# A change to a kernel

A Trainium2 kernel in raw Bass. Each change is traced through the code before it is run; then its result is given, and at the end why.

## The inputs

From the reference program:

~~~python
kernel_name = 'mk_xattn_ffn_d2_seqx_r4_66ac8f'
~~~

The reference program's inputs, by name, type and shape:

~~~text
x: float32 [2, 1024, 256]
ctx_1024: float32 [2, 64, 256]
L0_xattn_W_q: float32 [256, 256]
L0_xattn_W_k: float32 [256, 256]
L0_xattn_W_v: float32 [256, 256]
L0_xattn_W_fc: float32 [256, 256]
L0_ffn_gate_w: float32 [8, 256]
L0_ffn_experts_gate_up: float32 [8, 704, 256]
L0_ffn_experts_down: float32 [8, 256, 352]
L0_ffn_shared_gate_w: float32 [704, 256]
L0_ffn_shared_up_w: float32 [704, 256]
L0_ffn_shared_down_w: float32 [256, 704]
L0_ffn_shared_expert_gate_w: float32 [1, 256]
L1_xattn_Wq: float32 [256, 256]
L1_xattn_bq: float32 [256]
L1_xattn_Wk: float32 [256, 256]
L1_xattn_bk: float32 [256]
L1_xattn_Wv: float32 [256, 256]
L1_xattn_bv: float32 [256]
L1_xattn_Wo: float32 [256, 256]
L1_xattn_bo: float32 [256]
L1_ffn_Wr: float32 [8, 256]
L1_ffn_A: float32 [8, 64, 256]
L1_ffn_Bw: float32 [8, 256, 64]
~~~

## The kernel

This version passes the check below. Parts that the changes do not touch are left out, as marked.

~~~python
import concourse.bass as bass
from concourse import mybir
from contextlib import ExitStack
F32 = mybir.dt.float32
I32 = mybir.dt.int32
ALU = mybir.AluOpType
ACT = mybir.ActivationFunctionType
AX = mybir.AxisListType
ds = bass.ds
P = 128
B, S, D = 2, 1024, 256
NT = B * S // P
TB = NT // B
KD = D // P
UT = 2
UN = UT * P
NU = NT // UT
H, DH, SK = 16, 16, 64
HH = H // 2
E, I = 8, 352
# ... lines 21 to 27 left out
NB = 40
SLOTS = NB * P
R = 64
# ... lines 31 to 33 left out
def wait(engine, sem, value):
    if isinstance(value, int) and value <= 0:
        return
    engine.wait_ge(sem, value)
def tile0(i, b):
    return 2 * i + TB * b
def over_units(engine, unit):
    for b in range(B):
        unit(0, b, True, False)
    with engine.Fori(1, NU // 2 - 1) as i:
        for b in range(B):
            unit(i, b, False, False)
    for b in range(B):
        unit(NU // 2 - 1, b, False, True)
def over_pairs(engine, n, pair):
    pair(0)
    with engine.Fori(1, n) as i:
        pair(i)
class LayerNorm:
    def __init__(self, nc, ctx, name, mem):
        self.nc, self.mem = nc, mem
        self.stats_done = ctx.enter_context(nc.semaphore(name + "_stats_done"))
        self.mean_done = ctx.enter_context(nc.semaphore(name + "_mean_done"))
        self.var_ready = ctx.enter_context(nc.semaphore(name + "_var_ready"))
        self.rstd_ready = ctx.enter_context(nc.semaphore(name + "_rstd_ready"))
        self.xn_ready = ctx.enter_context(nc.semaphore(name + "_xn_ready"))
    def carry_wait(self, n):
        self.nc.vector.memset(self.mem["carry"][:, n:n + 1], 0.0)
    def stats(self, dve, x, i, b):
        u, m, nc = 2 * i + b, self.mem, self.nc
        for t in range(UT):
            nc.vector.bn_stats(m["stats"][:, b, t, :], x[:, ds(tile0(i, b) + t, 1), :]).then_inc(self.stats_done, 1)
        wait(dve, self.stats_done, UT * u + UT)
        self.carry_wait(0)
# ... lines 68 to 85 stand in the diff
    v_ready = ctx.enter_context(nc.semaphore(name + "_v_ready"))
    vb_zero = ctx.enter_context(nc.semaphore(name + "_vb_zero"))
# ... lines 88 to 90 left out
    with nc.Block() as block:
        @block.tensor
        def _(pe):
# ... lines 94 to 107 left out
        def _(act):
            act.wait_ge(kT_ready, 1)
            for hf in range(KD):
                if bk is None:
                    nc.scalar.activation(mem["kT"][:, hf, :], psK[:, hf, :], ACT.Copy).then_inc(kT_sb, 1)
                else:
                    nc.scalar.activation(mem["kT"][:, hf, :], psK[:, hf, :], ACT.Identity,
                                         bias=bk[:, hf:hf + 1]).then_inc(kT_sb, 1)
        @block.vector
        def _(dve):
# ... lines 118 to 130 left out
            for b in range(B):
                for hf in range(KD):
                    nc.vector.tensor_tensor(
                        kb[b][:, hf, :].rearrange("p (h k) -> p h k", h=HH),
                        mem["kT"][:, hf, b * SK:(b + 1) * SK].unsqueeze(1).to_broadcast([P, HH, SK]),
                        mem["head_of_row"][:, :].unsqueeze(2).to_broadcast([P, HH, SK]), ALU.mult).then_inc(kv_done, 1)
                    n += 1
            dve.wait_ge(kv_done, n)
def attention(nc, ctx, name, mem, psum, x, wq, wo, kb, vb, bq, bo, x_ready, x_count, combine=None):
    sem = lambda n: ctx.enter_context(nc.semaphore(f"{name}_{n}"))
    ln = LayerNorm(nc, ctx, name, mem)
    xt_ready, xT_ready, q_ready, qT_ready = sem("xt_ready"), sem("xT_ready"), sem("q_ready"), sem("qT_ready")
# ... lines 143 to 152 left out
    psW = psum[7][:, :].rearrange("p (t n) -> p t n", t=UT)
    xn, xT, qT, pw, pT, oT = mem["xn"], mem["xT"], mem["qT"], mem["pw"], mem["pT"], mem["oT"]
    pairs = NU // 2
# ... lines 156 to 164 stand in the diff
    with nc.Block() as block:
        @block.tensor
        def _(pe):
            def transpose_x(i, b):
                u = 2 * i + b
                wait(pe, ln.xn_ready, UT * u + UT)
                wait(pe, xT_ready, u)
                for t in range(UT):
                    for k in range(KD):
                        last = nc.tensor.transpose(psXT[:, k, t * P:(t + 1) * P], xn[:, b, t, k * P:(k + 1) * P],
                                                   mem["ident"][:, :])
                last.then_inc(xt_ready, 1)
            def project_q(i, b):
                u = 2 * i + b
                wait(pe, xT_ready, u + 1)
                wait(pe, qT_ready, KD * u)
                for hf in range(KD):
                    for k in range(KD):
                        last = nc.tensor.matmul(psQ[:, hf, :], wq[:, k, hf * P:(hf + 1) * P], xT[:, b, k, :],
                                                start=(k == 0), stop=(k == KD - 1))
                last.then_inc(q_ready, 1)
# ... lines 186 to 192 left out
            def transpose_p(i, b, s):
                u = 2 * i + b
                wait(pe, pn_ready, 4 * u + s + 1)
                wait(pe, pT_ready, 4 * u + s - 1)
                for j in range(4):
                    last = nc.tensor.transpose(psT[s % 2][:, j * P:(j + 1) * P], pw[:, s, j * P:(j + 1) * P],
                                               mem["ident"][:, :])
                last.then_inc(t_ready, 1)
# ... lines 201 to 210 left out
            def project_o(i, b):
                u = 2 * i + b
                wait(pe, oT_ready, u + 1)
                wait(pe, resid_done, u)
                for t in range(UT):
                    for k in range(KD):
# ... lines 217 to 240 stand in the diff
                project_o(pairs - 1, 1)
# ... lines 242 to 247 stand in the diff
                wait(act, q_ready, u - 1)
                nc.scalar.activation(xT[:, b, :, :], psXT[:, :, :], ACT.Copy).then_inc(xT_ready, 1)
            def copy_q(i, b):
# ... lines 251 to 253 left out
                for hf in range(KD):
                    if bq is None:
                        nc.scalar.activation(qT[:, b, hf, :], psQ[:, hf, :], ACT.Copy).then_inc(qT_ready, 1)
                    else:
                        nc.scalar.activation(qT[:, b, hf, :], psQ[:, hf, :], ACT.Identity,
                                             bias=bq[:, hf:hf + 1]).then_inc(qT_ready, 1)
            def exps(i, b, s):
                wait(act, sub_done, 4 * (2 * i + b) + s + 1)
                nc.scalar.activation(pw[:, s, :], pw[:, s, :], ACT.Exp, scale=SCALE).then_inc(exp_done, 1)
            def copy_pT(i, b, s):
                u = 2 * i + b
                t, hf = s // 2, s % 2
                wait(act, t_ready, 4 * u + s + 1)
                wait(act, av_ready, u - 1)
                nc.scalar.activation(pT[:, b, hf * 4:(hf + 1) * 4, t * P:(t + 1) * P],
                                     psT[s % 2][:, :].rearrange("p (j n) -> p j n", j=4), ACT.Copy).then_inc(pT_ready, 1)
            def copy_o(i, b):
                u = 2 * i + b
# ... lines 272 to 295 stand in the diff
        def _(dve):
            heads = lambda a: a.rearrange("p (h k) -> p h k", h=HH)
            def shift(i, b, s):
# ... lines 299 to 304 left out
                nc.vector.tensor_tensor(heads(pw[:, s, :]), heads(psS[s % 2][:, :]),
                                        mx.unsqueeze(2).to_broadcast([P, HH, SK]), ALU.subtract).then_inc(sub_done, 1)
            def weight_sums(i, b, s):
                n = 4 * (2 * i + b) + s
                wait(dve, exp_done, n + 1)
                nc.vector.tensor_reduce(mem["wsum"][:, s, :], heads(pw[:, s, :]), AX.X, ALU.add).then_inc(sum_done, 1)
                wait(dve, sum_done, n + 1)
                nc.vector.reciprocal(mem["winv"][:, s, :], mem["wsum"][:, s, :]).then_inc(inv_ready, 1)
            def residual(i, b):
                u = 2 * i + b
                wait(dve, wo_ready, u + 1)
                if bo is not None:
                    wait(dve, bias_done, UT * u + UT)
                rows = x[:, ds(tile0(i, b), UT), :]
                nc.vector.tensor_tensor(rows, psW[:, :, :], rows, ALU.add).then_inc(resid_done, 1)
            def norm_first(i, b):
                u = 2 * i + b
                if combine is not None:
                    wait(dve, y_here[b], 64 * i + 64)
                    for j in range(2):
                        for t in range(UT):
                            rows = x[:, ds(tile0(i, b) + t, 1), :].squeeze(1)
                            nc.vector.scalar_tensor_tensor(rows, mem["yg"][:, b, t, j, :],
                                                           combine["w"][:, j, ds(tile0(i, b) + t, 1)], rows,
                                                           ALU.mult, ALU.add).then_inc((y1_added, y2_added)[j], 1)
# ... lines 330 to 341 stand in the diff
                elif prev:
# ... lines 343 to 356 stand in the diff
        @block.gpsimd
        def _(pool):
            def gather(i, b):
                wait(pool, y2_added, UT * (2 * i + b - 1))
                for t in range(UT):
                    for j in range(2):
                        tl = tile0(i, b) + t
                        pool.indirect_dma_start(mem["yg"][:, b, t, j, :], None, combine["y"][:, :],
                                                bass.IndirectOffsetOnAxis(ap=combine["slot"][:, j, tl:tl + 1], axis=0),
                                                bounds_check=SLOTS - 1).then_inc(y_here[b], 16)
            def normalise_weights(i, b, s):
                wait(pool, inv_ready, 4 * (2 * i + b) + s + 1)
                view = pw[:, s, :].rearrange("p (h k) -> p h k", h=HH)
                nc.gpsimd.tensor_tensor(view, view, mem["winv"][:, s, :].unsqueeze(2).to_broadcast([P, HH, SK]),
                                        ALU.mult).then_inc(pn_ready, 1)
            def add_bias(i, b):
                wait(pool, ln.xn_ready, UT * (2 * i + b) + UT)
# ... lines 374 to 387 stand in the diff
                    gather(0, 0)
                ln.rstd(pool, 0, 0)
                if bo is not None:
                    add_bias(0, 0)
                if combine is not None:
                    gather(0, 1)
            def after():
                normalise_weights(pairs - 1, 1, 3)
            if combine is None:
                program(pool, steps, before, after)
            else:
                before()
                for i in range(pairs):
                    for b in range(B):
# ... lines 402 to 413 stand in the diff
    n = base
    def link(ins):
# ... lines 416 to 430 left out
def xattn_ffn_kernel(nc, x_in, ctxT_in, wq0, wk0, wv0, wo0, gate_in, egu_in, edown_in, sgate_in, sup_in, sdown_in,
                     wq1, bq1, wk1, bk1, wv1, bv1, wo1, bo1, wr_in, a_in, bw_in, out):
    ctx = ExitStack()
    with ctx:
        def sb(name, shape, dt=F32):
            return ctx.enter_context(nc.sbuf_tensor(name, shape, dt))
        def sem(name):
            return ctx.enter_context(nc.semaphore(name))
        psum = [ctx.enter_context(nc.psum_tensor(f"bank{n}", [P, 512], F32)) for n in range(8)]
# ... lines 440 to 442 left out
        xn2 = sb("xn2", [P, NT, D])
        mem = {
            "ident": sb("ident", [P, P]), "ones_row": sb("ones_row", [1, P]),
# ... lines 446 to 452 stand in the diff
        }
        big = sb("big", [P, 13 * 512])
        mem["pT"] = xn2[:, :, :].rearrange("p (b j) n -> p b j n", b=2)
        mem["oT"] = big[:, 0:1024].rearrange("p (b k n) -> p b k n", b=2, k=KD)
        mem["yg"] = big[:, 1024:3072].rearrange("p (b t j n) -> p b t j n", b=2, t=UT, j=2)
# ... lines 458 to 477 left out
        with nc.Block() as block:
            @block.sync
            def _(sp):
                sp.dma_start(mem["ctxT"][:, :, 0, :], split(ctxT_in)).then_inc(attn0_in, 16)
# ... lines 482 to 485 left out
                sp.dma_start(wk[:, :, :], split(wk0)).then_inc(attn0_in, 16)
                sp.dma_start(wv[:, :, :], split(wv0)).then_inc(attn0_in, 16)
                sp.dma_start(wq[0][:, :, :], split(wq0)).then_inc(attn0_in, 16)
                sp.dma_start(wo[0][:, :, :], split(wo0)).then_inc(attn0_in, 16)
# ... lines 490 to 498 left out
            def _(act):
# ... lines 500 to 506 left out
            def _(dve):
                nc.vector.memset(zeros[:, :], 0.0).then_inc(zero_made, 1)
                nc.vector.memset(mem["ones_row"][:, :], 1.0).then_inc(made, 1)
                nc.vector.memset(mem["mhalf"][:, :], -0.5).then_inc(made, 1)
            @block.gpsimd
            def _(pool):
# ... lines 513 to 525 left out
        xn2T = kvb[:, :].rearrange("p (k n) -> p k n", k=KD)
        lg = sb("lg", [P, NT, E + 1])
        ln = LayerNorm(nc, ctx, "ln2", mem)
        xt_ready, xT_ready, xT2_ready, kept, lg_ready, lg_taken = (
            sem("r_xt_ready"), sem("r_xT_ready"), sem("r_xT2_ready"), sem("r_kept"), sem("r_lg_ready"), sem("r_lg_taken"))
        xTv = mem["xT"]
        with nc.Block() as block:
            @block.sync
            def _(sp):
                for dst, src in ((wk, wk1), (wv, wv1), (wq[1], wq1), (wo[1], wo1)):
                    sp.dma_start(dst[:, :, :], split(src)).then_inc(attn1_in, 16)
                for n, src in enumerate((bq1, bk1)):
                    sp.dma_start(bcol[:, n, :], src.rearrange("(k p) -> p k", p=P),
                                 allow_slow_non_contiguous=True).then_inc(attn1_in, 16)
                sp.dma_start(bvrow[:, :], bv1.rearrange("(a n) -> a n", a=1)).then_inc(attn1_in, 16)
# ... lines 541 to 577 stand in the diff
                def route(i, b):
                    u = 2 * i + b
                    wait(pe, xT_ready, u + 1)
                    wait(pe, lg_taken, u - 1)
                    for t in range(UT):
                        for k in range(KD):
                            last = nc.tensor.matmul(psum[2 + b][:, t * (E + 1):(t + 1) * (E + 1)],
                                                    xTv[:, b, k, t * P:(t + 1) * P], gw[:, k, :],
                                                    start=(k == 0), stop=(k == KD - 1))
                    last.then_inc(lg_ready, 1)
                def unit(i, b, first, last_pair):
# ... lines 589 to 595 stand in the diff
                                                       mem["xn"][:, b, t, k * P:(k + 1) * P], mem["ident"][:, :])
                    last.then_inc(xt_ready, 1)
                    if not (first and b == 0):
                        route(*((i, 0) if b else (i - 1, 1)))
                over_units(pe, unit)
# ... lines 601 to 614 stand in the diff
        slot_f = sb("slot_f", [P, 2, NT])
        slot = sb("slot", [P, 2, NT], I32)
        rev = sb("rev", [P, E])
        before = sb("before", [P, P])
# ... lines 619 to 634 left out
        with nc.Block() as block:
            @block.gpsimd
            def _(pool):
                nc.gpsimd.iota(rev[:, :], [[-1, E]], base=E, channel_multiplier=0, allow_small_or_imprecise_dtypes=True).then_inc(cst, 1)
# ... lines 639 to 654 left out
            def _(act):
# ... lines 656 to 667 left out
            def _(pe):
# ... lines 669 to 692 left out
                def down(gi, par):
# ... lines 694 to 703 left out
                def pair(gi):
                    up(gi, 0)
                    up(gi, 1)
                    down(gi, 0)
                    down(gi, 1)
                over_pairs(pe, NSG // 2, pair)
            @block.vector
            def _(dve):
# ... lines 712 to 752 left out
                def hidden(gi, par):
                    for j in range(KS):
                        n = KS * (2 * gi + par) + j
                        rows = SR[j]
                        wait(dve, silu_done, n + 1)
                        wait(dve, u_ready, n + 1)
                        wait(dve, d_ready, 4 * (2 * gi + par - 1))
                        v.tensor_tensor(hT[0:rows, par, j, :], psum[2 + j % 2][0:rows, :], act_s[0:rows, j % 2, :],
                                        ALU.mult).then_inc(h_done, 1)
                def add(gi, par):
# ... lines 763 to 768 left out
                def pair(gi):
                    hidden(gi, 0)
                    hidden(gi, 1)
                    add(gi, 0)
                    add(gi, 1)
# ... lines 774 to 783 left out
        bx_in, bt_ready, bT_done, bg_ready, bu_ready, bsilu, bh_done, bht_ready, bhT_done, by_ready, by_done, by_out = (
            [sem(f"bx_in{c}") for c in range(2)], sem("bt_ready"), sem("bT_done"), sem("bg_ready"), sem("bu_ready"),
            sem("bsilu"), sem("bh_done"), sem("bht_ready"), sem("bhT_done"), sem("by_ready"), sem("by_done"),
            [sem(f"by_out{c}") for c in range(2)])
        HB = NB // 2
        with nc.Block() as block:
            @block.sync
            def _(sp):
# ... lines 792 to 800 left out
            def _(pool):
                with pool.Fori(0, HB) as i:
                    for c in range(2):
                        wait(pool, by_done, 2 * i + c + 1)
                        pool.dma_start(yg_dram[ds((2 * i + c) * P, P), :], yy[:, c, :]).then_inc(by_out[c], 16)
                for c in range(2):
                    pool.wait_ge(by_out[c], 16 * HB)
            @block.tensor
            def _(pe):
                pe.wait_ge(expert_in, 48)
                def transpose_x(i, c):
                    b = 2 * i + c
                    wait(pe, bx_in[c], 16 * i + 16)
                    wait(pe, bT_done, b)
                    for k in range(KD):
                        last = nc.tensor.transpose(psum[0][:, k * P:(k + 1) * P], xg[:, c, k * P:(k + 1) * P], mem["ident"][:, :])
                    last.then_inc(bt_ready, 1)
                def half(i, c, w, bank, done, taken, e):
                    b = 2 * i + c
                    wait(pe, bT_done, b + 1)
                    wait(pe, taken, b - 1)
                    for k in range(KD):
                        last = nc.tensor.matmul(psum[bank + c][:, 0:I], xgT[:, c, k, :], egu[:, k, ds(e * (2 * I) + w * I, I)],
                                                start=(k == 0), stop=(k == KD - 1))
                    last.then_inc(done, 1)
                def transpose_h(i, c):
                    b = 2 * i + c
                    wait(pe, bh_done, b + 1)
                    wait(pe, bhT_done, b)
                    for k in range(KI):
                        last = nc.tensor.transpose(psum[5][0:IR[k], k * P:(k + 1) * P], hh[:, c, k * P:k * P + IR[k]], mem["ident"][:, :])
                    last.then_inc(bht_ready, 1)
                def down(i, c, e):
                    b = 2 * i + c
                    wait(pe, bhT_done, b + 1)
                    wait(pe, by_done, b)
                    for k in range(KI):
                        last = nc.tensor.matmul(psum[6][:, 0:D], hgT[0:IR[k], c, k, :], edn[0:IR[k], k, ds(e * D, D)],
                                                start=(k == 0), stop=(k == KI - 1))
                    last.then_inc(by_ready, 1)
# ... lines 841 to 865 stand in the diff
                    b = 2 * i + c
                    wait(act, bt_ready, b + 1)
                    wait(act, bu_ready, b - 1)
                    nc.scalar.activation(xgT[:, c, :, :], psum[0][:, 0:D].rearrange("p (k n) -> p k n", k=KD), ACT.Copy).then_inc(bT_done, 1)
                def silu(i, c):
                    b = 2 * i + c
                    wait(act, bg_ready, b + 1)
                    wait(act, bh_done, b - 1)
                    nc.scalar.activation(hg[:, c, :], psum[1 + c][:, 0:I], ACT.Silu).then_inc(bsilu, 1)
                def copy_h(i, c):
                    b = 2 * i + c
                    wait(act, bht_ready, b + 1)
# ... lines 878 to 894 stand in the diff
                    b = 2 * i + c
                    wait(dve, bsilu, b + 1)
                    wait(dve, bu_ready, b + 1)
                    wait(dve, bht_ready, b - 1)
                    nc.vector.tensor_tensor(hh[:, c, :], psum[3 + c][:, 0:I], hg[:, c, :], ALU.mult).then_inc(bh_done, 1)
                def take_y(i, c):
                    b = 2 * i + c
                    wait(dve, by_ready, b + 1)
# ... lines 903 to 913 stand in the diff
        fa = big[:, 0:KR * D].rearrange("p (k n) -> p k n", k=KR)
        fb = big[:, KR * D:2 * KR * D].rearrange("p (k n) -> p k n", k=KR)
        fbg = big[:, 2 * KR * D:(2 + B) * KR * D].rearrange("p (b k n) -> p b k n", b=B, k=KR)
        o0 = (2 + B) * KR * D
        wb = big[:, o0:o0 + B * KD * D].rearrange("p (b k n) -> p b k n", b=B, k=KD)
        o1 = o0 + B * KD * D
# ... lines 920 to 933 stand in the diff
            @block.sync
            def _(sp):
                sp.dma_start(fa, a_in.rearrange("(k p) n -> p k n", p=P)).then_inc(ffn1_in, 16)
                sp.dma_start(fb, bw_in.rearrange("(k p) n -> p k n", p=P)).then_inc(ffn1_in, 16)
# ... lines 938 to 950 stand in the diff
                    u = 2 * i + b
                    wait(pe, ln3.xn_ready, UT * u + UT)
                    wait(pe, f_xT, u - 1)
                    for t in range(UT):
                        for k in range(KD):
                            last = nc.tensor.transpose(psum[b][:, k * UN + t * P:k * UN + (t + 1) * P],
                                                       mem["xn"][:, b, t, k * P:(k + 1) * P], mem["ident"][:, :])
                    last.then_inc(f_xt, 1)
                def back(i, b):
                    u = 2 * i + b
                    wait(pe, f_xT, u + 1)
                    wait(pe, f_added, u - 1)
# ... lines 963 to 966 left out
                    last.then_inc(f_y, 1)
# ... lines 968 to 970 left out
                pe.wait_ge(f_col, B * KD)
# ... lines 972 to 975 left out
                last.then_inc(f_lg, 1)
                pe.wait_ge(f_scaled, B * KR)
# ... lines 978 to 982 left out
                last.then_inc(f_w, 1)
                pe.wait_ge(f_wb, B)
                def pair(i):
                    for b in range(B):
                        back(i, b)
                        front(i + 1, b)
                over_pairs(pe, NU // 2 - 1, pair)
                for b in range(B):
                    back(NU // 2 - 1, b)
            @block.scalar
            def _(act):
                def copy(i, b):
# ... lines 995 to 1037 stand in the diff
                    nonlocal n
                    n += 1
                    ins.then_inc(f_sum, 1)
                    dve.wait_ge(f_sum, n)
                link(v.tensor_copy(gt["p"][:, :, :], psum[4][:, 0:B * E].rearrange("p (b e) -> p b e", b=B)))
                n = top_two(nc, dve, f_sum, n, gt["p"][:, :, :], rev[:, :].unsqueeze(1).to_broadcast([P, B, E]),
                            (gt["key"][:, :, :], gc["top1"][:, :], gt["hot1"][:, :, :], gt["rest"][:, :, :],
                             gc["top2"][:, :], gt["hot2"][:, :, :], gc["kmax"][:, :]), [P, B, E], -1e30)
                v.tensor_tensor(gc["d"][:, :], gc["top2"][:, :], gc["top1"][:, :], ALU.subtract).then_inc(f_g, 1)
                dve.wait_ge(f_exp, 1)
# ... lines 1048 to 1053 left out
                for b in range(B):
                    pairs = gt["gate"][:, b, :].rearrange("p (k q) -> p k q", q=2)
                    for q in range(2):
                        v.tensor_copy(gcol[q * R:(q + 1) * R, b, :], pairs[q * R:(q + 1) * R, :, q]).then_inc(f_gcol, 1)
                dve.wait_ge(f_gcol, 2 * B)
                dve.wait_ge(ffn1_in, 48)
# ... lines 1060 to 1076 stand in the diff
    from concourse import mybir as mb
    from concourse.bass_utils import run_bass_kernel_spmd as run
# ... lines 1079 to 1106 left out
~~~

## The check

Each version is built for the chip and then run in the instruction-level simulator with its race detector on. The run must end, and the outputs must be finite and agree with the reference within bounds. A version can fail by a data race, a semaphore race, a deadlock, NaN or inf, wrong values, a read of memory that it has not written, or a refusal by the build. The simulator fills memory that was never written with NaN and refuses most reads of bytes that still belong to an earlier tile.

## Change 1, to the kernel above

~~~diff
--- before.py
+++ after.py
@@ -68,18 +68,21 @@
         for t in range(UT):
             nc.vector.bn_aggr(m["mv"][:, b, t, :], m["stats"][:, b, t, :]).then_inc(self.mean_done, 1)
         wait(dve, self.mean_done, UT * u + UT)
+        wait(dve, self.rstd_ready, 2 * u - 2)
+        nc.vector.tensor_scalar(m["nmean"][:, b, :], m["mv"][:, b, :, 0], -1.0, None, ALU.mult).then_inc(self.var_ready, 1)
         nc.vector.tensor_scalar(m["var"][:, b, :], m["mv"][:, b, :, 1], EPS, None, ALU.add).then_inc(self.var_ready, 1)
     def rstd(self, pool, i, b):
         u, m, nc = 2 * i + b, self.mem, self.nc
-        wait(pool, self.var_ready, u + 1)
+        wait(pool, self.var_ready, UT * u + UT)
         nc.gpsimd.tensor_tensor(m["rstd"][:, b, :], m["var"][:, b, :], m["mhalf"][:, :], ALU.pow).then_inc(self.rstd_ready, 1)
-    def normalise(self, dve, x, i, b):
+        wait(pool, self.rstd_ready, 2 * u + 1)
+        nc.gpsimd.tensor_tensor(m["shift"][:, b, :], m["nmean"][:, b, :], m["rstd"][:, b, :], ALU.mult).then_inc(self.rstd_ready, 1)
+    def normalise(self, act, x, i, b):
         u, m, nc = 2 * i + b, self.mem, self.nc
-        wait(dve, self.rstd_ready, u + 1)
+        wait(act, self.rstd_ready, 2 * u + 2)
         for t in range(UT):
-            nc.vector.tensor_scalar(m["xn"][:, b, t, :], x[:, ds(tile0(i, b) + t, 1), :].squeeze(1),
-                                    m["mv"][:, b, t, 0:1], m["rstd"][:, b, t:t + 1],
-                                    ALU.subtract, ALU.mult).then_inc(self.xn_ready, 1)
+            nc.scalar.activation(m["xn"][:, b, t, :], x[:, ds(tile0(i, b) + t, 1), :].squeeze(1), ACT.Identity,
+                                 bias=m["shift"][:, b, t:t + 1], scale=m["rstd"][:, b, t:t + 1]).then_inc(self.xn_ready, 1)
 def kv_setup(nc, ctx, name, mem, psum, wk, wv, wsem, wcount, bk, bv, kb, vb):
     kT_ready = ctx.enter_context(nc.semaphore(name + "_kT_ready"))
     kT_sb = ctx.enter_context(nc.semaphore(name + "_kT_sb"))
@@ -156,9 +159,10 @@
     def program(engine, steps, before, after):
         def unit(i, b, first, last):
             prev = None if first and b == 0 else ((i, 0) if b else (i - 1, 1))
+            prev2 = None if first else (i - 1, b)
             nxt = None if last and b == 1 else ((i, 1) if b == 0 else (i + 1, 0))
             for s in range(4):
-                steps(i, b, s, prev, nxt)
+                steps(i, b, s, prev, prev2, nxt)
         before()
         over_units(engine, unit)
         after()
@@ -217,24 +221,26 @@
                         last = nc.tensor.matmul(psW[:, t, :], oT[:, b, k, t * P:(t + 1) * P], wo[:, k, :],
                                                 start=(k == 0), stop=(k == KD - 1))
                 last.then_inc(wo_ready, 1)
-            def steps(i, b, s, prev, nxt):
+            def steps(i, b, s, prev, prev2, nxt):
                 scores(i, b, s)
-                if s >= 2:
-                    transpose_p(i, b, s - 2)
+                if s == 3 and nxt:
+                    project_q(*nxt)
+                if s == 3:
+                    transpose_p(i, b, 0)
                 elif prev:
-                    transpose_p(*prev, s + 2)
-                if s == 1 and nxt:
+                    transpose_p(*prev, s + 1)
+                if s == 1 and prev2:
+                    project_o(*prev2)
+                if s == 2 and nxt:
                     transpose_x(*nxt)
-                if s == 2 and nxt:
-                    project_q(*nxt)
-                if s == 2 and prev:
+                if s == 3 and prev:
                     values(*prev)
-                if s == 3 and prev:
-                    project_o(*prev)
             def before():
                 transpose_x(0, 0)
                 project_q(0, 0)
             def after():
+                transpose_p(pairs - 1, 1, 1)
+                project_o(pairs - 1, 0)
                 transpose_p(pairs - 1, 1, 2)
                 transpose_p(pairs - 1, 1, 3)
                 values(pairs - 1, 1)
@@ -242,6 +248,9 @@
             program(pe, steps, before, after)
         @block.scalar
         def _(act):
+            def normalise(i, b):
+                wait(act, xt_ready, 2 * i + b - 1)
+                ln.normalise(act, x, i, b)
             def copy_xT(i, b):
                 u = 2 * i + b
                 wait(act, xt_ready, u + 1)
@@ -272,24 +281,29 @@
                 wait(act, av_ready, u + 1)
                 wait(act, wo_ready, u - 1)
                 nc.scalar.activation(oT[:, b, :, :], psO[:, :, :], ACT.Copy).then_inc(oT_ready, 1)
-            def steps(i, b, s, prev, nxt):
-                if s >= 2:
-                    copy_pT(i, b, s - 2)
-                elif prev:
-                    copy_pT(*prev, s + 2)
+            def steps(i, b, s, prev, prev2, nxt):
+                if s == 3:
+                    exps(i, b, s)
+                    if nxt:
+                        copy_q(*nxt)
+                    copy_pT(i, b, 0)
+                    if prev:
+                        copy_o(*prev)
+                else:
+                    if prev:
+                        copy_pT(*prev, s + 1)
+                    exps(i, b, s)
                 if s == 1 and nxt:
+                    normalise(*nxt)
+                if s == 2 and nxt:
                     copy_xT(*nxt)
-                if s == 2 and nxt:
-                    copy_q(*nxt)
-                exps(i, b, s)
-                if s == 2 and prev:
-                    copy_o(*prev)
             def before():
+                normalise(0, 0)
                 copy_xT(0, 0)
                 copy_q(0, 0)
             def after():
-                copy_pT(pairs - 1, 1, 2)
-                copy_pT(pairs - 1, 1, 3)
+                for s in (1, 2, 3):
+                    copy_pT(pairs - 1, 1, s)
                 copy_o(pairs - 1, 1)
             program(act, steps, before, after)
         @block.vector
@@ -330,12 +344,7 @@
                         wait(dve, (y1_added, y2_added)[j], UT * u + UT)
                     ln.carry_wait(1)
                 ln.stats(dve, x, i, b)
-            def norm_second(i, b):
-                wait(dve, xt_ready, 2 * i + b - 1)
-                ln.normalise(dve, x, i, b)
-            def steps(i, b, s, prev, nxt):
-                if s == 1 and nxt:
-                    norm_second(*nxt)
+            def steps(i, b, s, prev, prev2, nxt):
                 shift(i, b, s)
                 if s >= 1:
                     weight_sums(i, b, s - 1)
@@ -343,14 +352,14 @@
                     weight_sums(*prev, 3)
                 if s == 0 and nxt:
                     norm_first(*nxt)
-                if s == 3 and prev:
-                    residual(*prev)
+                if s == 2 and prev2:
+                    residual(*prev2)
             def before():
                 wait(dve, x_ready, x_count)
                 norm_first(0, 0)
-                norm_second(0, 0)
             def after():
                 weight_sums(pairs - 1, 1, 3)
+                residual(pairs - 1, 0)
                 residual(pairs - 1, 1)
                 dve.wait_ge(resid_done, NU)
             program(dve, steps, before, after)
@@ -374,14 +383,14 @@
                 for t in range(UT):
                     rows = x[:, ds(tile0(i, b) + t, 1), :].squeeze(1)
                     nc.gpsimd.tensor_tensor(rows, rows, bo[:, :], ALU.add).then_inc(bias_done, 1)
-            def steps(i, b, s, prev, nxt):
+            def steps(i, b, s, prev, prev2, nxt):
                 if s >= 1:
                     normalise_weights(i, b, s - 1)
                 elif prev:
                     normalise_weights(*prev, 3)
                 if s == 0 and nxt:
                     ln.rstd(pool, *nxt)
-                if s == 1 and nxt and bo is not None:
+                if s == 2 and nxt and bo is not None:
                     add_bias(*nxt)
             def before():
                 if combine is not None:
@@ -402,12 +411,9 @@
                         prev = None if i + b == 0 else ((i, 0) if b else (i - 1, 1))
                         nxt = None if (i, b) == (pairs - 1, 1) else ((i, 1) if b == 0 else (i + 1, 0))
                         for s in range(4):
-                            steps(i, b, s, prev, nxt)
-                            if s == 1 and i + 1 < pairs and b == 0:
-                                pass
-                            if s == 3 and nxt and nxt[0] < pairs and 2 * nxt[0] + nxt[1] + 1 < NU:
-                                n2 = 2 * nxt[0] + nxt[1] + 1
-                                gather(n2 // 2, n2 % 2)
+                            steps(i, b, s, prev, None, nxt)
+                            if s == 3 and i + 1 < pairs:
+                                gather(i + 1, b)
                 after()
 def top_two(nc, dve, sem, base, p, rev, work, shape, low):
     key, top1, hot1, rest, top2, hot2, kmax = work
@@ -446,7 +452,7 @@
             "head_of_row": sb("head_of_row", [P, HH]), "ctxT": sb("ctxT", [P, KD, 1 + B, P]),
             "kT": sb("kT", [P, KD, B * SK]),
             "stats": sb("stats", [P, 2, UT, 6]), "mv": sb("mv", [P, 2, UT, 2]), "var": sb("var", [P, 2, UT]),
-            "rstd": sb("rstd", [P, 2, UT]), "carry": sb("carry", [P, 2]), "mhalf": sb("mhalf", [P, UT]),
+            "rstd": sb("rstd", [P, 2, UT]), "nmean": sb("nmean", [P, 2, UT]), "shift": sb("shift", [P, 2, UT]), "carry": sb("carry", [P, 2]), "mhalf": sb("mhalf", [P, UT]),
             "xn": sb("xn", [P, 2, UT, D]), "xT": sb("xT", [P, 2, KD, UN]), "qT": sb("qT", [P, 2, KD, UN]),
             "mx": sb("mx", [P, 2, HH]), "pw": sb("pw", [P, 4, 512]), "wsum": sb("wsum", [P, 4, HH]),
             "winv": sb("winv", [P, 4, HH]),
@@ -541,37 +547,33 @@
                 sp.dma_start(bo_all[:, :], bo1.partition_broadcast(P)).then_inc(attn1_in, 16)
             @block.vector
             def _(dve):
-                def keep_xT(i, b):
+                def keep(i, b):
                     u = 2 * i + b
-                    wait(dve, xt_ready, u + 1)
-                    for k in range(KD):
-                        nc.vector.tensor_copy(xn2T[:, k, ds(tile0(i, b) * P, UN)], psum[b][:, k * UN:(k + 1) * UN]).then_inc(xT2_ready, 1)
-                def keep_logits(i, b):
-                    wait(dve, lg_ready, 2 * i + b + 1)
+                    wait(dve, xT_ready, u + 1)
+                    nc.vector.tensor_copy(xn2T[:, :, ds(tile0(i, b) * P, UN)], xTv[:, b, :, :]).then_inc(xT2_ready, 1)
+                    wait(dve, lg_ready, u + 1)
                     nc.vector.tensor_copy(lg[:, ds(tile0(i, b), UT), :],
                                           psum[2 + b][:, 0:UT * (E + 1)].rearrange("p (t e) -> p t e", t=UT)).then_inc(lg_taken, 1)
                 def unit(i, b, first, last):
                     ln.stats(dve, x, i, b)
-                    prev = (i, 0) if b else (i - 1, 1)
-                    if not (first and b == 0):
-                        keep_xT(*prev)
-                    wait(dve, kept, UT * (2 * i + b - 1))
-                    wait(dve, xt_ready, 2 * i + b - 1)
-                    ln.normalise(dve, x, i, b)
-                    if not (first and b == 0):
-                        keep_logits(*prev)
+                    if not first:
+                        keep(i - 1, b)
                 over_units(dve, unit)
-                keep_xT(NU // 2 - 1, 1)
-                keep_logits(NU // 2 - 1, 1)
+                keep(NU // 2 - 1, 0)
+                keep(NU // 2 - 1, 1)
                 dve.wait_ge(lg_taken, NU)
             @block.gpsimd
             def _(pool):
-                def unit(i, b, *_):
-                    ln.rstd(pool, i, b)
+                def keep(i, b):
                     wait(pool, ln.xn_ready, UT * (2 * i + b) + UT)
                     for t in range(UT):
                         nc.gpsimd.tensor_copy(xn2[:, ds(tile0(i, b) + t, 1), :], mem["xn"][:, b, t:t + 1, :]).then_inc(kept, 1)
+                def unit(i, b, first, last):
+                    ln.rstd(pool, i, b)
+                    if not (first and b == 0):
+                        keep(*((i, 0) if b else (i - 1, 1)))
                 over_units(pool, unit)
+                keep(NU // 2 - 1, 1)
             @block.tensor
             def _(pe):
                 pe.wait_ge(router_in, 16)
@@ -589,7 +591,6 @@
                     u = 2 * i + b
                     wait(pe, ln.xn_ready, UT * u + UT)
                     wait(pe, xT_ready, u - 1)
-                    wait(pe, xT2_ready, KD * (u - 1))
                     for t in range(UT):
                         for k in range(KD):
                             last = nc.tensor.transpose(psum[b][:, k * UN + t * P:k * UN + (t + 1) * P],
@@ -601,14 +602,22 @@
                 route(NU // 2 - 1, 1)
             @block.scalar
             def _(act):
-                def unit(i, b, *_):
+                def copy(i, b):
                     u = 2 * i + b
                     wait(act, xt_ready, u + 1)
-                    wait(act, xT2_ready, KD * (u + 1))
                     wait(act, lg_ready, u - 1)
+                    wait(act, xT2_ready, u - 1)
                     nc.scalar.activation(xTv[:, b, :, :], psum[b][:, :].rearrange("p (k n) -> p k n", k=KD),
                                          ACT.Copy).then_inc(xT_ready, 1)
+                def unit(i, b, first, last):
+                    u = 2 * i + b
+                    wait(act, kept, UT * (u - 1))
+                    wait(act, xt_ready, u - 1)
+                    ln.normalise(act, x, i, b)
+                    if not (first and b == 0):
+                        copy(*((i, 0) if b else (i - 1, 1)))
                 over_units(act, unit)
+                copy(NU // 2 - 1, 1)
         hot = {n: sb("rt_" + n, [P, NT, E]) for n in ("p", "key", "hot1", "rest", "hot2", "mask", "slots")}
         col = {n: sb("rc_" + n, [P, NT]) for n in ("max", "sum", "inv", "kmax", "sg")}
         wtop = sb("wtop", [P, 2, NT])
@@ -841,25 +850,33 @@
                 next_e = [pe.alloc_register(f"next_expert{c}") for c in range(2)]
                 def load_experts(i):
                     pe.reg_load(next_e, be[0:1, ds(2 * i, 2)])
-                def pair(i, last=False):
+                last_e = pe.alloc_register("last_expert")
+                def pair(i, first=False, last=False):
                     e0, e1 = [pe.snap(r, min_val=0, max_val=E - 1) for r in next_e]
                     half(i, 0, 0, 1, bg_ready, bsilu, e0)
+                    if not first:
+                        transpose_h(i - 1, 1)
+                    transpose_x(i, 1)
                     half(i, 0, 1, 3, bu_ready, bh_done, e0)
+                    if not first:
+                        down(i - 1, 1, pe.snap(last_e, min_val=0, max_val=E - 1))
+                    half(i, 1, 0, 1, bg_ready, bsilu, e1)
                     if not last:
                         load_experts(i + 1)
-                    transpose_x(i, 1)
                     transpose_h(i, 0)
-                    half(i, 1, 0, 1, bg_ready, bsilu, e1)
-                    down(i, 0, e0)
-                    half(i, 1, 1, 3, bu_ready, bh_done, e1)
                     if not last:
                         transpose_x(i + 1, 0)
-                    transpose_h(i, 1)
-                    down(i, 1, e1)
+                    half(i, 1, 1, 3, bu_ready, bh_done, e1)
+                    down(i, 0, e0)
+                    pe.reg_mov(last_e, e1)
                 load_experts(0)
                 transpose_x(0, 0)
-                over_pairs(pe, HB - 1, pair)
-                pair(HB - 1, True)
+                pair(0, first=True)
+                with pe.Fori(1, HB - 1) as i:
+                    pair(i)
+                pair(HB - 1, last=True)
+                transpose_h(HB - 1, 1)
+                down(HB - 1, 1, pe.snap(last_e, min_val=0, max_val=E - 1))
             @block.scalar
             def _(act):
                 def copy_x(i, c):
@@ -878,17 +895,21 @@
                     wait(act, by_ready, b - 1)
                     nc.scalar.activation(hgT[:, c, 0:2, :], psum[5][:, 0:2 * P].rearrange("p (k n) -> p k n", k=2), ACT.Copy)
                     nc.scalar.activation(hgT[0:IR[2], c, 2, :], psum[5][0:IR[2], 2 * P:3 * P], ACT.Copy).then_inc(bhT_done, 1)
-                def pair(i, last):
+                def pair(i, first=False, last=False):
                     silu(i, 0)
+                    if not first:
+                        copy_h(i - 1, 1)
                     copy_x(i, 1)
+                    silu(i, 1)
                     copy_h(i, 0)
-                    silu(i, 1)
                     if not last:
                         copy_x(i + 1, 0)
-                    copy_h(i, 1)
                 copy_x(0, 0)
-                over_pairs(act, HB - 1, lambda i: pair(i, False))
-                pair(HB - 1, True)
+                pair(0, first=True)
+                with act.Fori(1, HB - 1) as i:
+                    pair(i)
+                pair(HB - 1, last=True)
+                copy_h(HB - 1, 1)
             @block.vector
             def _(dve):
                 def hidden(i, c):
@@ -903,11 +924,19 @@
                     if not isinstance(i, int) or i >= 1:
                         wait(dve, by_out[c], 16 * i)
                     nc.vector.tensor_copy(yy[:, c, :], psum[6][:, 0:D]).then_inc(by_done, 1)
-                def pair(i):
-                    for c in range(2):
-                        hidden(i, c)
-                        take_y(i, c)
-                over_pairs(dve, HB, pair)
+                hidden(0, 0)
+                hidden(0, 1)
+                take_y(0, 0)
+                hidden(1, 0)
+                take_y(0, 1)
+                with dve.Fori(1, HB - 1) as i:
+                    hidden(i, 1)
+                    take_y(i, 0)
+                    hidden(i + 1, 0)
+                    take_y(i, 1)
+                hidden(HB - 1, 1)
+                take_y(HB - 1, 0)
+                take_y(HB - 1, 1)
         kv_setup(nc, ctx, "kv1", mem, psum, wk, wv, attn1_in, 16 * 8, bcol[:, 1, :], bvrow, kb, vb)
         attention(nc, ctx, "attn1", mem, psum, x, wq[1], wo[1], kb, vb, bcol[:, 0, :], bo_all, attn1_in, 16 * 8,
                   combine={"w": wtop, "slot": slot, "y": yg_dram})
@@ -920,14 +949,15 @@
         xcol = big[:, o1:o1 + B * KD * P].rearrange("p (b k n) -> p b k n", b=B, k=KD)
         o2 = o1 + B * KD * P
         fo = big[:, o2:o2 + 2 * UT * D].rearrange("p (b t n) -> p b t n", b=2, t=UT)
+        fs = xn2[:, 0:2 * UT, :].rearrange("p (b t) n -> p b t n", b=2)
         wr = sb("wr", [P, KD, E])
         gt = {n: sb("gt_" + n, [P, B, E]) for n in ("p", "key", "hot1", "rest", "hot2", "gate")}
         gc = {n: sb("gc_" + n, [P, B]) for n in ("top1", "top2", "kmax", "d", "e", "den", "inv")}
         gcol = sb("gcol", [P, B, KR])
         ln3 = LayerNorm(nc, ctx, "ln3", mem)
-        f_xt, f_xT, f_col, f_lg, f_g, f_exp, f_gcol, f_scaled, f_w, f_wb, f_y, f_added, f_out, f_sum, f_dma = (
+        f_xt, f_xT, f_col, f_lg, f_g, f_exp, f_gcol, f_scaled, f_w, f_wb, f_y, f_added, f_out, f_sum, f_sum2 = (
             sem(n) for n in ("f_xt", "f_xT", "f_col", "f_lg", "f_g", "f_exp", "f_gcol", "f_scaled", "f_w", "f_wb", "f_y",
-                             "f_added", "f_out", "f_sum", "f_dma"))
+                             "f_added", "f_out", "f_sum", "f_sum2"))
         f_store = [sem(f"f_store{b}") for b in range(2)]
         out_t = out.rearrange("(t p) n -> p t n", p=P)
         with nc.Block() as block:
@@ -938,13 +968,23 @@
                 sp.dma_start(wr[:, :, :], split(wr_in)).then_inc(ffn1_in, 16)
                 with sp.Fori(0, NU // 2) as i:
                     for b in range(B):
-                        wait(sp, f_out, 2 * i + b + 1)
+                        wait(sp, f_added, 2 * i + b + 1)
                         sp.dma_start(out_t[:, ds(tile0(i, b), UT), :], fo[:, b, :, :]).then_inc(f_store[b], 16)
                 for b in range(B):
                     sp.wait_ge(f_store[b], 16 * NU // 2)
             @block.gpsimd
             def _(pool):
-                over_units(pool, lambda i, b, *_: ln3.rstd(pool, i, b))
+                def add_norm(i, b):
+                    wait(pool, ln3.xn_ready, UT * (2 * i + b) + UT)
+                    wait(pool, f_added, 2 * i + b - 1)
+                    nc.gpsimd.tensor_tensor(fs[:, b, :, :], mem["xn"][:, b, :, :], x[:, ds(tile0(i, b), UT), :],
+                                            ALU.add).then_inc(f_sum2, 1)
+                def unit(i, b, first, last):
+                    ln3.rstd(pool, i, b)
+                    if not (first and b == 0):
+                        add_norm(*((i, 0) if b else (i - 1, 1)))
+                over_units(pool, unit)
+                add_norm(NU // 2 - 1, 1)
             @block.tensor
             def _(pe):
                 def front(i, b):
@@ -995,43 +1035,50 @@
                     u = 2 * i + b
                     wait(act, f_xt, u + 1)
                     wait(act, f_y, u - 1)
-                    if isinstance(i, int) or True:
-                        nc.scalar.activation(xTv[:, b, :, :], psum[b][:, :].rearrange("p (k n) -> p k n", k=KD),
-                                             ACT.Copy).then_inc(f_xT, 1)
-                copy(0, 0)
-                copy(0, 1)
+                    nc.scalar.activation(xTv[:, b, :, :], psum[b][:, :].rearrange("p (k n) -> p k n", k=KD),
+                                         ACT.Copy).then_inc(f_xT, 1)
+                def normalise(i, b):
+                    wait(act, f_xt, 2 * i + b - 1)
+                    wait(act, f_sum2, 2 * i + b - 1)
+                    ln3.normalise(act, x, i, b)
+                for b in range(B):
+                    normalise(0, b)
+                    copy(0, b)
+                for b in range(B):
+                    normalise(1, b)
                 act.wait_ge(f_g, 1)
                 nc.scalar.activation(gc["e"][:, :], gc["d"][:, :], ACT.Exp).then_inc(f_exp, 1)
                 act.wait_ge(f_w, 1)
                 for b in range(B):
                     nc.scalar.activation(wb[:, b, :, :], psum[6 + b][:, :].rearrange("p (k n) -> p k n", k=KD),
                                          ACT.Copy).then_inc(f_wb, 1)
-                with act.Fori(1, NU // 2) as i:
+                with act.Fori(1, NU // 2 - 1) as i:
                     for b in range(B):
                         copy(i, b)
+                        normalise(i + 1, b)
+                for b in range(B):
+                    copy(NU // 2 - 1, b)
             @block.vector
             def _(dve):
                 v = nc.vector
                 def front(i, b):
                     ln3.stats(dve, x, i, b)
-                    wait(dve, f_xt, 2 * i + b - 1)
-                    wait(dve, f_added, 2 * i + b - 1)
-                    ln3.normalise(dve, x, i, b)
                 def back(i, b, later):
                     u = 2 * i + b
                     wait(dve, f_y, u + 1)
+                    wait(dve, f_sum2, u + 1)
                     if later:
                         wait(dve, f_store[b], 16 * i)
                     v.tensor_tensor(fo[:, b, :, :], psum[2 + b][:, :].rearrange("p (t n) -> p t n", t=UT),
-                                    mem["xn"][:, b, :, :], ALU.add).then_inc(f_added, 1)
-                    wait(dve, f_added, u + 1)
-                    v.tensor_tensor(fo[:, b, :, :], fo[:, b, :, :], x[:, ds(tile0(i, b), UT), :], ALU.add).then_inc(f_out, 1)
+                                    fs[:, b, :, :], ALU.add).then_inc(f_added, 1)
                 front(0, 0)
                 front(0, 1)
                 dve.wait_ge(f_xT, 2)
                 for b in range(B):
                     for k in range(KD):
                         v.tensor_copy(xcol[:, b, k, :], xTv[:, b, k, 0:1].to_broadcast([P, P])).then_inc(f_col, 1)
+                for b in range(B):
+                    front(1, b)
                 dve.wait_ge(f_lg, 1)
                 n = 0
                 def link(ins):
@@ -1060,17 +1107,17 @@
                 for b in range(B):
                     for k in range(KR):
                         v.tensor_scalar(fbg[:, b, k, :], fb[:, k, :], gcol[:, b, k:k + 1], None, ALU.mult).then_inc(f_scaled, 1)
-                back(0, 0, False)
-                front(1, 0)
-                back(0, 1, False)
-                front(1, 1)
-                with dve.Fori(1, NU // 2 - 1) as i:
+                for b in range(B):
+                    front(2, b)
+                    back(0, b, False)
+                with dve.Fori(1, NU // 2 - 2) as i:
+                    for b in range(B):
+                        front(i + 2, b)
+                        back(i, b, True)
+                for i in (NU // 2 - 2, NU // 2 - 1):
                     for b in range(B):
                         back(i, b, True)
-                        front(i + 1, b)
-                for b in range(B):
-                    back(NU // 2 - 1, b, True)
-                dve.wait_ge(f_out, NU)
+                dve.wait_ge(f_added, NU)
 def kernel(**inputs):
     import numpy as np
     import concourse.bacc as bacc
~~~

### Trace

**Step 1. The hunks in order.**
- LayerNorm: `stats` adds `nmean` and a wait on `rstd_ready`; `rstd` adds `shift`; `normalise` moves to the scalar engine; `var_ready` and `rstd_ready` become two per unit.
- `program`: adds `prev2`.
- - Attention tensor steps: `transpose_p`, `transpose_x`, `project_q`, `values` and `project_o` shift later.
- Attention scalar: `normalise` enters; the copies are reordered.
- Attention vector: `norm_second` leaves; `residual` takes `prev2`.
- Attention pool: `add_bias` goes to s=2; the gather is re-indexed.
- `mem`: adds `nmean` and `shift`.
- Router: `keep` is split between vector and pool; `xT2_ready` is one per unit.
- Experts: tensor, scalar and vector are skewed by one block; register `last_e` is added.
- Final FFN: `fs` in `xn2`, `f_sum2`, `add_norm`; stores wait on `f_added`.

**Step 2. LayerNorm counts.** For u=0 the vector engine raises `var_ready` to 2 and the pool waits `UT*u+UT`=2. The pool raises `rstd_ready` to 1, waits `2*u+1`=1 before reading `rstd`, then makes it 2; the scalar engine waits 2. At u=2 the vector engine waits `2*u-2`=2 before overwriting `nmean[0]` and `var[0]`, so both pool reads of unit 0 are over. At u=7 the waits are 12, 16, 15 and 16.

Is `mv[b]` overwritten too early by `bn_aggr` of u=2? Its readers are now only vector instructions of unit 0. The wait on `stats_done` ahead of `bn_aggr` counts unit 2's `bn_stats`, issued after those reads on a queue that the Trainium skill gives as strict FIFO, so the reads are over; `mean_done` covers the read after the write.

The arithmetic is `x*rstd + (-mean*rstd)`. The Trainium skill allows scale and bias as `[128,1]` pointers on an ACTIVATE, and all operands sit in SBUF.

**Step 3. Are `rstd[b]` and `shift[b]` overwritten while the scalar engine reads them?** In attention, the pool runs `rstd(u+1)` at s=0 of u, after `normalise_weights(*prev, 3)`. That needs the exps of u-1, whose scores descend from `xn` of u-1. So `normalise(u-1)` is over. In the router, `keep(u-2)` precedes `rstd(u)` and waits `xn_ready` at 2(u-1). `add_norm` does likewise in the FFN. No overlap remains.

**Step 4. Attention, tensor against scalar.** In unit u the tensor queue runs S0, TP(u-1,1); S1, TP(u-1,2), O(u-2); S2, TP(u-1,3), X(u+1); S3, Q(u+1), TP(u,0), V(u-1). The scalar queue runs CP(u-1,1), E0; CP(u-1,2), E1, N(u+1); CP(u-1,3), E2, CX(u+1); E3, CQ(u+1), CP(u,0), CO(u-1).

TP(u-1,3) needs the pool's s=0 product, hence vector sums at s=0, hence E3 of u-1: earlier. N(u+1) needs `rstd(u+1)`, from stats at vector s=0; that stats waits for `rstd(u-1)`. X(u+1) needs N, and Q needs CX, which needs only E2. No cycle.

Could `shift(u,s)` overwrite `pw[s]` before its transpose? Part of its waits is left out, but scores(u,s) is issued after TP(u-1,s) for each s, and matmuls complete in program order per the Trainium skill. `shift` reads those scores, so the slot is free.

**Step 5. Attention buffers.** `xn[b]`: `wait(act, xt_ready, 2 * i + b - 1)` puts the transpose of two units back first. `pT[b]`: `av_ready` u-1 means V(u-2) is done, issued at s=3 of u-1. `oT[b]`: CO(u-1) waits `wo_ready` u-2, so O(u-3) is done. `psW`: O(u-2) waits `resid_done` u-2, met at s=2 of u-1.

Tail: units 2 to 7 give O(0) to O(5); `after` gives O(6) and O(7), and residuals 6 and 7. O(7) waits `resid_done` 7, which residual 6 gives.

`add_bias(u+1)` waits `xn_ready`, so it cannot change `x` under `normalise`; the residual waits `bias_done`.

The gather formerly took u+2 at s=3; `gather(i + 1, b)` is also u+2, with the same guard. It waits `UT*(u+1)`, the additions of unit u from the same `yg[b]`.

**Step 6. Router.** Vector: stats(u), keep(u-2). Pool: rstd(u), keep(u-1). Scalar: normalise(u), copy(u-1). Tensor: transposes(u), route(u-1).

At u=2, vector keep(0) needs copy(0) and route(0), both in turn 1 of their queues. Scalar normalise(2) waits `kept` 2, given by pool keep(0) in turn 1. copy(u) waits `lg_ready` and `xT2_ready` u-1, so both readers of `xTv[b]` two units back are done. Dropping the `xT2_ready` wait on the tensor engine is harmless: `psum[b]` is now read only by copy, covered by `xT_ready` u-1. At the end keep(6) and keep(7) meet copy(7) and route(7). The shapes match, `[P,KD,UN]` on both sides.

**Step 7. Experts, HB=20.** Tensor pair i: G(2i), TH(2i-1), X(2i+1), U(2i), D(2i-1), G(2i+1), TH(2i), X(2i+2), U(2i+1), D(2i). Scalar: silu(2i), CH(2i-1), CX(2i+1), silu(2i+1), CH(2i), CX(2i+2). Vector: hidden(2i+1), take(2i), hidden(2i+2), take(2i+1).

D(2i-1) waits `by_done` 2i-1, from take(2i-2), which precedes hidden(2i) in the vector queue. TH(2i) waits hidden(2i), fed by U(2i) and silu(2i), both earlier. D(2i) waits take(2i-1), fed by D(2i-1). CX(2i+2) waits `bu_ready` 2i+1, from U(2i). No cycle, and blocks run in ascending order on every semaphore.

First trip: no block -1 is touched. Last: hidden(39), take(38), take(39), with TH(39) and D(39) after `pair`.

Is the expert number for D(2i-1) right? `pe.reg_mov(last_e, e1)` closes the pair and `pe.snap(last_e, ...)` comes in the next; `e1` is a snap taken before `load_experts` rewrites `next_e`. The value is that of block 2i-1. Whether `reg_mov` accepts a snapped value, and how many registers are left, the Trainium skill does not say.

**Step 8. Final FFN.** Vector: stats 0,1; xcol; stats 2,3; gates; stats 4, back 0; stats 5, back 1; one trip with stats 6, back 2, stats 7, back 3; backs 4 to 7.

Scalar normalise(3) waits `f_sum2` 2, from add_norm(1) in pool turn 2 after rstd(2); stats 2 precedes the gate wait, so `f_g` is reached. Stats 7 waits `rstd_ready` 12, from rstd(5), behind add_norm(3), which waits `f_added` 2: backs 0 and 1 are done. normalise(7) waits `f_sum2` 6; add_norm(5) needs back 3, which follows stats 7. No cycle.

`fs[b]` is guarded by `f_added` u-1, `xn[b]` by both `f_xt` and `f_sum2`, `fo[b]` by `f_store[b]` 16i. The `xn2` bytes behind `fs` were `pT`, whose last readers are in an earlier block. `add_norm` reads SBUF only, legal for the pool.

**Step 9. Space.** The two new tiles hold 16 bytes per partition each; the printed total cannot be formed.

**Step 10. Weighing.** No trace reached a fault. The riskiest new access is the scalar write of `xn[b]` in the FFN while the pool may still read it; `wait(act, f_sum2, 2 * i + b - 1)` closes it. What stays open is builder acceptance of the register move and the left-out waits. The forecast is that it passes.

Verdict before the run: it passes the check (chance of passing: 77 in 100).

### Result

The version passed the check.

## Why change 1 passed

A near version failed with a data race:

~~~text
RaceCondition: Single-core race (core 0)
WRITE(nmean) without proper synchronization with prior op READ(nmean) which is Pool instruction #61, but this WRITE is only synchronized with Pool instructions through #59.
Prior Instruction I-1615 :  PL TensorTensor wait:S[ln2_rstd_ready]>=1 out=[dt.float32@shift_set:[[4, 128], [1, 2]]] in=[dt.float32@nmean_set:[[4, 128], [1, 2]], dt.float32@rstd_set:[[4, 128], [1, 2]]] op=AluOpType.mult  update:S[ln2_rstd_ready]++1
[cut]
~~~

From that version to this one:

~~~diff
--- before.py
+++ after.py
@@ -69,4 +69,5 @@
             nc.vector.bn_aggr(m["mv"][:, b, t, :], m["stats"][:, b, t, :]).then_inc(self.mean_done, 1)
         wait(dve, self.mean_done, UT * u + UT)
+        wait(dve, self.rstd_ready, 2 * u - 2)
         nc.vector.tensor_scalar(m["nmean"][:, b, :], m["mv"][:, b, :, 0], -1.0, None, ALU.mult).then_inc(self.var_ready, 1)
         nc.vector.tensor_scalar(m["var"][:, b, :], m["mv"][:, b, :, 1], EPS, None, ALU.add).then_inc(self.var_ready, 1)
@@ -1062,5 +1063,4 @@
                 v = nc.vector
                 def front(i, b):
-                    wait(dve, ln3.rstd_ready, 2 * (2 * i + b) - 2)
                     ln3.stats(dve, x, i, b)
                 def back(i, b, later):
@@ -1078,4 +1078,6 @@
                     for k in range(KD):
                         v.tensor_copy(xcol[:, b, k, :], xTv[:, b, k, 0:1].to_broadcast([P, P])).then_inc(f_col, 1)
+                for b in range(B):
+                    front(1, b)
                 dve.wait_ge(f_lg, 1)
                 n = 0
@@ -1106,6 +1108,4 @@
                     for k in range(KR):
                         v.tensor_scalar(fbg[:, b, k, :], fb[:, k, :], gcol[:, b, k:k + 1], None, ALU.mult).then_inc(f_scaled, 1)
-                for b in range(B):
-                    front(1, b)
                 for b in range(B):
                     front(2, b)
~~~

The easiest break was `nmean[b]`, which has two slots. The vector engine writes it in `stats`, and the pool reads it in the second instruction of `rstd`.

In the router, vector turn 2 runs `ln.stats(dve, x, i, b)` before `keep(i - 1, b)`. Nothing earlier on that queue therefore shows that the pool has finished unit 0.

`wait(dve, self.rstd_ready, 2 * u - 2)` closes this. At u=2 it waits for 2, which is both pool increments of unit 0, so its reads of `var` and `nmean` are over.

The near version had a similar wait only in `front` of the last block, on `ln3.rstd_ready`. Its message names `ln2_rstd_ready` and a multiply waiting for 1, so the read is unit 0's. The write is likely unit 2's; its id is not printed. The rule that a write must be ordered after a prior read comes from the message.

That version also placed `front(1, b)` after the gate work. By the code, the scalar `normalise(1, 0)` would wait for `rstd_ready` 6 before reaching `f_exp`, while the vector engine would wait for `f_exp` before `stats` 2. That deadlock is not run, because the race came first. Here `front(1, b)` precedes `dve.wait_ge(f_lg, 1)`.

The pass settles nothing about the chip.

The trace in hindsight. The forecast was right. Step 2 decided it: the wait value is 2 at u=2 and 12 at u=7, as stated. Step 8 also caught the second risk with "stats 2 precedes the gate wait".

Step 4 is false in "CX, which needs only E2": `copy_xT` also waits `xt_ready` at u + 1 and `q_ready` at u - 1 of its own unit. The order it lists still has no cycle.

Step 10 ranked the scalar write of `xn[b]` as riskiest; the near version broke at `nmean`.

Step 4 left part of the `shift` waits open as unprinted, and Step 9 could not form the space total. The pass settles both for this build and simulator, along with Step 7's doubt about `reg_mov` and the register count.

To carry over. When a helper shared by several blocks gains a double-buffered value passed between engines, check in each block that the write two units later waits for the earlier read; here attention's other chains do not order the router's `stats`.
